# A change to a kernel

A Trainium2 kernel in raw Bass. Each change is traced through the code before it is run; then its result is given, and at the end why.

## The inputs

From the reference program:

~~~python
kernel_name = 'mk_lm_tower_d2_tok_ids512_r4_a0b03f'
~~~

The reference program's inputs, by name, type and shape:

~~~text
x: int32 [4, 512]
itok_BS_0_4999: int32 [4, 512]
fside_BS_numeric_value: float32 [4, 512]
mask_BS_i1_0: int32 [4, 512]
L0_tok_event_table: float32 [5000, 128]
L0_tok_value_table: float32 [1250, 128]
L0_tok_w1: float32 [1, 64]
L0_tok_b1: float32 [64]
L0_tok_w2: float32 [64, 128]
L0_tok_b2: float32 [128]
L0_attn_Wq: float32 [128, 128]
L0_attn_bq: float32 [128]
L0_attn_Wk: float32 [128, 128]
L0_attn_bk: float32 [128]
L0_attn_Wv: float32 [128, 128]
L0_attn_bv: float32 [128]
L0_attn_Wo: float32 [128, 128]
L0_attn_bo: float32 [128]
L0_ffn_Wq: float32 [128, 1024]
L0_ffn_bq: float32 [1024]
L0_ffn_keys: float32 [8, 2, 64, 64]
L0_ffn_w_down: float32 [4096, 128]
L0_ffn_w_up: float32 [4096, 128]
L1_attn_w_q: float32 [128, 512]
L1_attn_w_k: float32 [128, 512]
L1_attn_w_v: float32 [128, 512]
L1_attn_w_out: float32 [512, 128]
L1_attn_b_out: float32 [128]
L1_ffn_gate_weight: float32 [128, 16]
L1_ffn_w1: float32 [16, 128, 128]
L1_ffn_b1: float32 [16, 128]
L1_ffn_w2: float32 [16, 128, 128]
L1_ffn_b2: float32 [16, 128]
~~~

## The kernel

This version passes the check below. Parts that the changes do not touch are left out, as marked.

~~~python
import concourse.bass as bass
from concourse import mybir
from contextlib import ExitStack
def tower(nc, x_idx, val_idx, num_rows, mask_idx, event_table, value_table, tok_w1, tok_b1, tok_w2b2,
          a0_wqkv, a0_bqkv, a0_wo, a0_bo, pk_wqT, pk_bq, pk_keys, pk_down, pk_up,
          a1_wq, a1_wk, a1_wv, a1_wo, a1_bo, moe_gate, moe_w1, moe_b1, moe_w2, moe_b2, out):
    F32, F16, F32R = mybir.dt.float32, mybir.dt.float16, mybir.dt.float32r
    I32, U32, U16 = mybir.dt.int32, mybir.dt.uint32, mybir.dt.uint16
    ALU, ACT, AX = mybir.AluOpType, mybir.ActivationFunctionType, mybir.AxisListType
    ds = bass.ds
    P = 128
    B, S, D = 4, 512, 128
    TPB = S // P
    NT = B * TPB
    EPS = 1e-5
    HD = tok_w1.shape[0]
    H = 8
    UNITS = H * TPB
    DH0 = D // H
    AUG = 32
    HPG = P // AUG
    DH1 = 64
# ... lines 23 to 25 left out
    HALF = P // 2
# ... lines 27 to 29 left out
    P_UNIT = 1024.0
    NG = NV // 4
# ... lines 32 to 40 stand in the diff
            return ctx.enter_context(nc.sbuf_tensor(name, shape, dt))
        def sem(name):
            return ctx.enter_context(nc.semaphore(name))
        bank = [ctx.enter_context(nc.psum_tensor(f"bank{i}", [P, 512], F32))[:, :] for i in range(2)]
        quad = ctx.enter_context(nc.psum_tensor("quad", [P, 4, 512], F32))
        bank += [quad[:, i, :] for i in range(4)]
        bank += [ctx.enter_context(nc.psum_tensor(f"bank{i}", [P, 512], F32))[:, :] for i in (6, 7)]
        uvpT16 = bank[7].bitcast(F16)[:, 256:256 + 4 * P].rearrange("p (n t) -> p n t", n=4)
        h = sb("h", [P, NT * D])
        ident = sb("ident", [P, P])
        ones = sb("ones", [P, P])
        mhalf = sb("mhalf", [P, TPB * H])
        phalf = sb("phalf", [P, TPB * H])
        def h_tile(t):
            return h[:, ds(t * D, D)]
# ... lines 56 to 59 left out
        xn = sb("xn", [P, TPB, D])
        xnT = sb("xnT", [P, S])
        w2b2 = sb("w2b2", [HD + 1, D])
        bo0 = sb("bo0", [1, D])
        bo1 = sb("bo1", [1, D])
        gate_w = sb("gate_w", [P, NE])
        b1e = sb("b1e", [P, NE])
# ... lines 67 to 74 stand in the diff
        wu = wu_t[:].rearrange("p (v d) -> p v d", v=NV)
        class Scope:
            def __init__(self):
                self.stack = ExitStack()
            def sb(self, name, shape, dt=F32):
                return self.stack.enter_context(nc.sbuf_tensor(name, shape, dt))
            def close(self):
                self.stack.close()
        class AttentionMemory:
            def __init__(self, n, sc, k_parts):
                self.qT = sc.sb(n + "_qT", [P, H, S], F32R)
                self.kT = sc.sb(n + "_kT", [P, k_parts, H, S], F32R)
                self.v = sc.sb(n + "_v", [P, TPB, H, P], F32R)
                self.eT = sc.sb(n + "_eT", [P, 2, 2, TPB, S], F32R)
                self.e = sc.sb(n + "_e", [P, 3, S])
                self.en = sc.sb(n + "_en", [P, 3, S])
                self.negmax = sc.sb(n + "_negmax", [P, 4])
                self.rowsum = sc.sb(n + "_rowsum", [P, 4])
                self.rrec = sc.sb(n + "_rrec", [P, 4])
        num_b, tanhT = wd_t[0:HD, 0:B * S], wd_t[0:HD + 1, B * S:2 * B * S]
        ev_rows, vv_rows = wu_t[:, 0:NT * D], wu_t[:, NT * D:2 * NT * D]
        idx_e = sb("idx_e", [P, NT], I32)
        idx_v = sb("idx_v", [P, NT], I32)
        mask_i = sb("mask_i", [P, NT], I32)
        mask_f = sb("mask_f", [P, NT])
# ... lines 100 to 118 stand in the diff
        vals_t = sC.sb("vals", [P, NV * P])
        vals = vals_t[:].rearrange("p (v t) -> p v t", v=NV)
# ... lines 121 to 159 left out
        mD = AttentionMemory("a1", sD, 2)
        oT1 = sD.sb("oT1", [P, H, S])
# ... lines 162 to 176 left out
        affT = sE.sb("affT", [P, S])[:]
        work = sE.sb("work", [P, S])[:]
        gT = sE.sb("gT", [P, S])[:]
        gN = sE.sb("gN", [P, S])[:]
        top8 = sE.sb("top8", [P, 8])
# ... lines 182 to 188 stand in the diff
        tanh_done, emb_ps, h_ready = sem("tanh_done"), sem("emb_ps"), sem("h_ready")
        out_dma = sem("out_dma")
        class LN:
            def __init__(self, n):
# ... lines 193 to 195 left out
                self.ps = sem(n + "_xnT_in_psum")
                self.sb = sem(n + "_xnT_in_sbuf")
        lnB, lnC, lnD, lnE = LN("lnB"), LN("lnC"), LN("lnD"), LN("lnE")
        class ATT:
            def __init__(self, n, mem, oT, group, scale):
                self.mem, self.oT, self.group, self.scale = mem, oT, group, scale
                self.groups = H // group
                self.qk = sem(n + "_logits_in_psum")
                self.mx = sem(n + "_max_ready")
                self.ex = sem(n + "_exp_done")
                self.rc = sem(n + "_sum_inverted")
                self.nr = sem(n + "_exp_normalised")
                self.tr = sem(n + "_expT_in_psum")
                self.hi = sem(n + "_expT_hi")
                self.lo = sem(n + "_expT_lo")
                self.pv = sem(n + "_pv_done")
# ... lines 212 to 223 stand in the diff
        sc_ps, sc_sb, idx_rdy, i8e_rdy = sem("scores_in_psum"), sem("scores_in_sbuf"), sem("first_indices"), sem("indices_expanded")
        best, pexp, uvp_rdy = sem("best_ready"), sem("pexp"), sem("uvp_ready")
# ... lines 226 to 229 left out
        lg_ps, lg_exp_in, lg_exp, aff_rdy = sem("gate_in_psum"), sem("gate_exp_in"), sem("gate_exp"), sem("aff_ready")
        affT_ps, affT_sb, gT_rdy, gN_ps, gN_rdy = sem("affT_in_psum"), sem("affT_in_sbuf"), sem("gT_ready"), sem("gN_in_psum"), sem("gN_ready")
# ... lines 232 to 237 stand in the diff
            sp.dma_start(idx_e[:], x_idx).then_inc(ld_idx, 16)
            sp.dma_start(idx_v[:], val_idx).then_inc(ld_idx, 16)
            sp.dma_start(mask_i[:], mask_idx).then_inc(ld_tok, 16)
            sp.dma_start(num_b, num_rows.partition_broadcast(HD)).then_inc(ld_tok, 16)
# ... lines 242 to 255 stand in the diff
            sp.dma_start(wu_t[:], pk_up).then_inc(ld_exp, 16)
            sp.wait_ge(a0.add, B)
            sp.dma_start(vals_t[:, 0:1024], pk_wqT).then_inc(ld_pk, 16)
            sp.dma_start(vals_t[:, 1024:2048], pk_keys).then_inc(ld_pk, 16)
            sp.wait_ge(relu_rdy, NT * NV // IG)
            sp.dma_start(wq1, a1_wq).then_inc(ld_a1, 16)
            sp.dma_start(wk1, a1_wk).then_inc(ld_a1, 16)
            sp.dma_start(wv1, a1_wv).then_inc(ld_a1, 16)
            sp.wait_ge(ffn_add, NT)
            sp.dma_start(wo1[:], a1_wo.rearrange("p (h d) -> p h d", h=H)).then_inc(ld_wo1, 16)
            sp.dma_start(w1_flat, moe_w1).then_inc(ld_moe, 16)
            sp.dma_start(w2_flat, moe_w2).then_inc(ld_moe, 16)
            for n, b in enumerate((1, 2, 3, 0)):
                sp.wait_ge(seq_done, n + 1)
                sp.dma_start(out[b].rearrange("(j p) d -> p j d", p=P),
                             h[:, b * S:(b + 1) * S].rearrange("p (j d) -> p j d", j=TPB)).then_inc(out_dma, 16)
            sp.wait_ge(out_dma, 16 * B)
        @block.gpsimd
        def _(pool):
            nc.gpsimd.memset(ident[:], 0.0)
            nc.gpsimd.memset(ones[:], 1.0)
            nc.gpsimd.memset(mhalf[:], -0.5)
            nc.gpsimd.memset(phalf[:], 0.5)
# ... lines 279 to 293 stand in the diff
            def normalise(a, b):
                m = a.mem
                for s in range(UNITS):
                    pool.wait_ge(a.rc, b * UNITS + s + 1)
                    if s >= 3:
                        pool.wait_ge(a.tr, b * UNITS + s - 2)
# ... lines 300 to 318 stand in the diff
            nc.gpsimd.iota(iota8[:], [[1, TOP], [0, HK]], base=0, channel_multiplier=0,
                           allow_small_or_imprecise_dtypes=True)
            nc.gpsimd.tensor_copy(ident16[:], ident[:])
            nc.gpsimd.memset(psp[:], 0.0)
            nc.gpsimd.memset(ones_r[:].bitcast(F32), 1.0).then_inc(consts, 1)
            def weigh_second(t):
                for n, (c, k, slot) in enumerate(((0, 0, 2), (0, 1, 0), (1, 1, 1), (2, 1, 0), (3, 1, 1))):
# ... lines 326 to 342 left out
        def _(act):
            def copy_xnT(ln, i, n=S, src=None, dst=None):
                act.wait_ge(ln.ps, i + 1)
                nc.scalar.copy(xnT[:, 0:n] if dst is None else dst,
                               bank[7][:, 0:n]).then_inc(ln.sb, 1)
            def attention(a, b, next_ln=None):
                m = a.mem
                def exp(s):
# ... lines 351 to 353 left out
                    nc.scalar.activation(m.e[:, s % 3, :], bank[LOGITS[s % 3]][:, :], ACT.Exp,
                                         bias=m.negmax[:, s % 4:s % 4 + 1],
                                         accum_out=m.rowsum[:, s % 4:s % 4 + 1]).then_inc(a.ex, 1)
                def expT_hi(s):
                    hd, j = s // TPB, s % TPB
# ... lines 359 to 363 left out
                def outT(g):
                    act.wait_ge(a.pv, b * UNITS + TPB * a.group * (g + 1))
                    nc.scalar.copy(a.oT[:, g, :], bank[4 + g % 2]).then_inc(a.ots, 1)
                for s in range(UNITS + 9):
                    if s < UNITS:
                        exp(s)
                    if 0 <= s - 3 < UNITS:
# ... lines 371 to 374 left out
                    if s == UNITS + 4 and next_ln is not None:
                        copy_xnT(next_ln, b + 1)
            act.wait_ge(ld_tok, 80)
# ... lines 378 to 415 stand in the diff
            act.wait_ge(kb_zero, 1)
            for n in range(2):
                act.wait_ge(kw_ps, n + 3)
                nc.scalar.copy(keyb[0:1, n * 512:(n + 1) * 512], bank[2 + n][0:1, :]).then_inc(kw_sb, 1)
            def copy_xnT_tile(t):
                copy_xnT(lnC, t, P, dst=xnT_tile(t))
# ... lines 422 to 546 left out
        def _(dve):
            V = nc.vector
            def ln_stats(ln, first, n):
                for j in range(n):
                    V.bn_stats(stats[:, j, :], h_tile(first + j))
                dve.drain()
                for j in range(n):
                    V.bn_aggr(mv[:, j, :], stats[:, j, :])
                dve.drain()
                V.tensor_scalar(veps[:, 0:n], mv[:, 0:n, 1], EPS, None, ALU.add).then_inc(ln.var, 1)
            def ln_scale(ln, i, first, n):
                if ln is lnE and i:
                    dve.wait_ge(ln.ps, i)
                dve.wait_ge(ln.rstd, i + 1)
                for j in range(n):
                    last = V.tensor_scalar(xn[:, j, :], h_tile(first + j), mv[:, j, 0:1], rstd[:, j:j + 1],
                                           ALU.subtract, ALU.mult)
                last.then_inc(ln.xn, 1)
            def layer_norm(ln, i, first, n):
                ln_stats(ln, first, n)
                ln_scale(ln, i, first, n)
            def attention(a, b, next_ln=None):
                m = a.mem
                def rowmax(s):
                    dve.wait_ge(a.qk, b * UNITS + s + 1)
                    V.tensor_reduce(m.negmax[:, s % 4:s % 4 + 1], bank[LOGITS[s % 3]][:, :], AX.X, ALU.max,
                                    negate=True).then_inc(a.mx, 1)
# ... lines 574 to 578 left out
                def expT_lo(s):
                    hd, j = s // TPB, s % TPB
                    dve.wait_ge(a.hi, b * UNITS + s + 1)
                    part = m.eT[:, hd % 2, :, :, j * P:(j + 1) * P]
                    V.tensor_tensor(part[:, 1], bank[2 + s % 2].rearrange("p (c n) -> p c n", c=TPB),
                                    part[:, 0].bitcast(F32), ALU.subtract).then_inc(a.lo, 1)
                for s in range(UNITS + 4):
# ... lines 586 to 589 left out
                    if 0 <= s - 4 < UNITS:
                        expT_lo(s - 4)
                    if s == UNITS and next_ln is not None:
                        ln_stats(next_ln, (b + 1) * TPB, TPB)
                    if s == UNITS + 2 and next_ln is not None:
                        ln_scale(next_ln, b + 1, (b + 1) * TPB, TPB)
            def residual(a, b):
# ... lines 597 to 692 stand in the diff
            def half_max(t):
# ... lines 694 to 902 left out
        def _(pe):
            mm, tp = nc.tensor.matmul, nc.tensor.transpose
            def transpose_xn(ln, i, n=TPB):
                pe.wait_ge(ln.xn, i + 1)
                for j in range(n):
                    last = tp(bank[7][:, j * P:(j + 1) * P], xn[:, j, :], ident[:])
                last.then_inc(ln.ps, 1)
            def attention(a, b, logits, next_ln=None):
# ... lines 911 to 918 left out
                def pv(s):
                    hd, c = s // TPB, s % TPB
# ... lines 921 to 930 left out
                for s in range(UNITS + 8):
# ... lines 932 to 939 left out
                    if s == UNITS + 3 and next_ln is not None:
                        transpose_xn(next_ln, b + 1)
            def project(a, b, wo, bo):
                pe.wait_ge(a.ots, b * a.groups + a.groups)
                for j in range(TPB):
                    dst = bank[6][:, j * D:(j + 1) * D]
                    for g in range(a.groups):
# ... lines 947 to 997 stand in the diff
            for k, lhs in enumerate((wqT_s, bqb_s)):
                for q in range(2):
                    for n in range(H // 2):
                        hd = q * (H // 2) + n
                        last = mm(bank[2 * k + q][:, n * P:(n + 1) * P], lhs[:, hd, :], keys_s[:, hd, :],
# ... lines 1003 to 1006 left out
            pe.wait_ge(consts, 2)
            pe.wait_ge(ld_exp, 32)
            def scores(t, inner_done):
# ... lines 1010 to 1018 left out
                for q in range(2):
                    span = slice(q * 512, (q + 1) * 512)
# ... lines 1021 to 1173 left out
    P, H, NK = 128, 8, 64
# ... lines 1175 to 1222 left out
~~~

## The check

Each version is built for the chip and then run in the instruction-level simulator with its race detector on. The run must end, and the outputs must be finite and agree with the reference within bounds. A version can fail by a data race, a semaphore race, a deadlock, NaN or inf, wrong values, a read of memory that it has not written, or a refusal by the build. The simulator fills memory that was never written with NaN and refuses most reads of bytes that still belong to an earlier tile. The race detector takes semaphore waits and drains, with what follows from them, as order. Queue order serves between TensorE's matmuls and transposes, except in the row-tile case below; on another engine it does not order a compute instruction's write after an earlier compute instruction's read, whatever the distance. It also counts as data races, when nothing orders them, two engines on one PSUM bank and 32-partition quadrant, reads included; two matmuls from different row tiles of one tiling mode into one bank and quadrant; and two Pool instructions in which different Q7 cores both read or both write the same 16 partitions, the cores being counted from each operand's start partition. A wait on an engine's compute instruction covers its earlier compute instructions. Most reads of SBUF or PSUM bytes last written under another tensor's name are refused, padding included.

## Change 1, to the kernel above

~~~diff
--- before.py
+++ after.py
@@ -32,9 +32,11 @@
     IG = 4
     NE, CAP = 16, S // 16 * 2
     EP = 32
-    EMB = (0, 4, 5, 6)
     VD, VP = GP - 1, GP + 1
     LOGITS = (0, 1, 6)
+    NU0 = B * UNITS
+    PAIRS, SLOTS = H // 2, 6
+    VB = HPG * (P + AUG)
     GATED = 9
     with ExitStack() as ctx:
         def sb(name, shape, dt=F32):
@@ -67,8 +69,10 @@
         b2e = sb("b2e", [P, D])
         bq_s = sb("bq_s", [P, H])
         wo0 = sb("wo0", [P, H // HPG, D])
-        wqkv0 = sb("wqkv0", [P, 3 * D])
-        bqkv0 = sb("bqkv0", [P, 3 * D])
+        qkv_wb = sb("qkv_wb", [P, 2, 4 * D])
+        q_mean = sb("q_mean", [P, 2, H])
+        wqkv0, bqkv0 = qkv_wb[:, 0, :], qkv_wb[:, 1, :]
+        half_mask = sb("half_mask", [P, 1])
         wd_t = sb("wd", [P, NV * P])
         wu_t = sb("wu", [P, NV * D])
         wd = wd_t[:].rearrange("p (v u) -> p v u", v=NV)
@@ -100,19 +104,27 @@
         w1c = sb("w1c", [HD, 1])
         b1c = sb("b1c", [HD, 1])
         sB = Scope()
-        mB = AttentionMemory("a0", sB, 1)
+        qT0 = sB.sb("a0_qT", [P, SLOTS, S], F32R)
+        kT0 = sB.sb("a0_kT", [P, SLOTS, 2, S], F32R)
+        v0 = sB.sb("a0_v", [P, 2, TPB * H // HPG, VB], F32R)
+        eT0 = sB.sb("a0_eT", [P, 2, 2, TPB, S], F32R)
+        e0 = sB.sb("a0_e", [P, 3, S])
+        en0 = sB.sb("a0_en", [P, 3, S])
+        negmax0 = sB.sb("a0_negmax", [P, 4])
+        rowsum0 = sB.sb("a0_rowsum", [P, 4])
+        rrec0 = sB.sb("a0_rrec", [P, 4])
         oT0 = sB.sb("oT0", [P, H // HPG, S])
-        qkv0 = sB.sb("qkv0", [P, TPB, 3 * D])
-        q_aug = sB.sb("q_aug", [P, TPB * H, AUG])
-        k_aug = sB.sb("k_aug", [P, TPB * H, AUG])
-        q_st = sB.sb("q_st", [P, TPB * H, 4, AUG])
-        k_st = sB.sb("k_st", [P, TPB * H, 2, 2, AUG])
+        qkv0 = sB.sb("qkv0", [P, TPB, 4 * D])
+        q_aug = sB.sb("q_aug", [P, TPB, H, 2, AUG])
+        k_aug = sB.sb("k_aug", [P, TPB, H, 2, AUG])
+        sq0 = sB.sb("sq0", [P, 2, TPB, D])
         st0 = sB.sb("st0", [P, 12, TPB, H])
-        dev, dev2, k2, q2 = [q_st[:, :, n, 0:DH0].rearrange("p (j h) d -> p j h d", j=TPB) for n in range(4)]
-        q4 = qkv0[:, :, 0:D].rearrange("p j (h d) -> p j h d", h=H)
-        k4 = qkv0[:, :, D:2 * D].rearrange("p j (h d) -> p j h d", h=H)
-        qa = q_aug[:].rearrange("p (j h) a -> p j h a", j=TPB)
-        ka = k_aug[:].rearrange("p (j h) a -> p j h a", j=TPB)
+        dev2, k2 = [sq0[:, n].rearrange("p j (h d) -> p j h d", h=H) for n in range(2)]
+        q2 = k2
+        q4, k4, dev = [qkv0[:, :, n * D:(n + 1) * D].rearrange("p j (h d) -> p j h d", h=H) for n in (0, 1, 3)]
+        qa, ka = q_aug[:, :, :, 0, :], k_aug[:, :, :, 0, :]
+        def v0_diag(n, part):
+            return v0[:, n % 2].rearrange("p (j g) (a r) -> p j g a r", j=TPB, a=HPG)[:, :, :, :, part * DH0:(part + 1) * DH0]
         sB.close()
         sC = Scope()
         relu_in_t = sC.sb("relu_in", [P, 2, NV, P])
@@ -182,7 +194,7 @@
         hidT = sE.sb("hidT", [P, 2, S])
         y0 = sE.sb("y0", [P, NE, S])
         sE.close()
-        consts, v_zero = sem("consts_ready"), sem("v0_cleared")
+        consts = sem("consts_ready")
         ld_idx, ld_tok, ld_a0, ld_pk, ld_exp = sem("ld_idx"), sem("ld_tok"), sem("ld_a0"), sem("ld_pk"), sem("ld_exp")
         ld_a1, ld_moe = sem("ld_a1"), sem("ld_moe")
         gath = [sem(f"rows_gathered{b}") for b in range(B)]
@@ -212,12 +224,15 @@
                 self.ots = sem(n + "_outT_in_sbuf")
                 self.proj = sem(n + "_projected")
                 self.add = sem(n + "_h_added")
-        a0, a1 = ATT("a0", mB, oT0, HPG, 1.0), ATT("a1", mD, oT1, 1, DH1 ** -0.5)
+        a0, a1 = ATT("a0", None, oT0, HPG, 1.0), ATT("a1", mD, oT1, 1, DH1 ** -0.5)
+        v_zero0, ld_qkv = sem("v0_blocks_cleared"), sem("ld_qkv")
         qkv_ps, qkv_sb = sem("qkv_in_psum"), sem("qkv_in_sbuf")
-        squares, dev_rdy, k_aug_rdy = sem("squares"), sem("q_centred"), sem("k_aug_ready")
-        sig2, sigma, nf, enf, aug = sem("q_var"), sem("q_sigma"), sem("q_nf"), sem("q_exp_nf"), sem("aug_ready")
-        st_hi, st_lo, v0_hi, v0_lo = sem("stack_hi"), sem("stack_lo"), sem("v0_hi"), sem("v0_lo")
-        augT_ps, augT_act, augT_dve = sem("augT_in_psum"), sem("augT_by_act"), sem("augT_by_dve")
+        wdev_rdy, ka_copied, sq_k, sq_dev, sq_q = (sem("centred_weights"), sem("k_copied"), sem("k_squares"),
+                                                  sem("dev_squares"), sem("q_squares"))
+        k_sum, k_dup, sig2, sigma = sem("k_aug_ready"), sem("k_aug_doubled"), sem("q_var"), sem("q_sigma")
+        nf, enf, q_rdy, q_dup = sem("q_nf"), sem("q_exp_nf"), sem("q_aug_ready"), sem("q_aug_doubled")
+        v0_hi, v0_lo = sem("v0_hi"), sem("v0_lo")
+        augT_ps, augT_hi, augT_lo = sem("augT_in_psum"), sem("augT_hi"), sem("augT_lo")
         p1_ps, p1_hi, p1_lo = sem("proj1_in_psum"), sem("proj1_hi"), sem("proj1_lo")
         bq_b, kw_ps, kw_sb, kb_lo = sem("bq_spread"), sem("keyw_in_psum"), sem("keyw_in_sbuf"), sem("keyb_lo")
         kb_zero = sem("keyb_cleared")
@@ -232,6 +247,10 @@
         hid_ps, hid_sb, y_ps, y_add, b2_ps = sem("hid_in_psum"), sem("hid_ready"), sem("y_in_psum"), sem("y_added"), sem("b2_in_psum")
         seq_done = sem("sequence_done")
         y0_sb, ld_wo1 = sem("y0_in_sbuf"), sem("ld_wo1")
+        def qkv_bank(n, j):
+            return 7 if n else j
+        def chunk_bank(n, u):
+            return (7, 7, 7, 7, 7, 4, 7, 4)[u] if n else (4, 5, 6, 7, 0, 1, 2, 3)[u]
         block = ctx.enter_context(nc.Block())
         @block.sync
         def _(sp):
@@ -242,14 +261,14 @@
             sp.dma_start(w1c[:], tok_w1).then_inc(ld_tok, 16)
             sp.dma_start(b1c[:], tok_b1).then_inc(ld_tok, 16)
             sp.dma_start(w2b2[:], tok_w2b2).then_inc(ld_tok, 16)
+            sp.dma_start(wqkv0[:, 0:3 * D], a0_wqkv).then_inc(ld_qkv, 16)
+            sp.dma_start(bqkv0[:, 0:3 * D], a0_bqkv.partition_broadcast(P)).then_inc(ld_qkv, 16)
             sp.dma_start(bo0[:], a0_bo).then_inc(ld_a0, 16)
             sp.dma_start(bo1[:], a1_bo).then_inc(ld_a1, 16)
             sp.dma_start(gate_w[:], moe_gate).then_inc(ld_moe, 16)
             sp.dma_start(b1e[:], moe_b1).then_inc(ld_moe, 16)
             sp.dma_start(bq_s[:], pk_bq).then_inc(ld_pk, 16)
             sp.dma_start(b2e[:], moe_b2).then_inc(ld_moe, 16)
-            sp.dma_start(wqkv0[:], a0_wqkv).then_inc(ld_a0, 16)
-            sp.dma_start(bqkv0[:], a0_bqkv.partition_broadcast(P)).then_inc(ld_a0, 16)
             sp.dma_start(wo0[:], a0_wo.rearrange("p (g d) -> p g d", g=H // HPG)).then_inc(ld_a0, 16)
             sp.wait_ge(h_ready, B)
             sp.dma_start(wd_t[:], pk_down).then_inc(ld_exp, 16)
@@ -279,15 +298,18 @@
             pool.drain()
             nc.gpsimd.affine_select(out=ident[:], in_=ident[:], compare_op=ALU.not_equal, fill=1.0, base=0,
                                     pattern=[[-1, P]], channel_multiplier=1).then_inc(consts, 1)
-            def gather(b):
-                for t in range(b * TPB, (b + 1) * TPB):
-                    for rows, idx, table in ((ev_rows, idx_e, event_table), (vv_rows, idx_v, value_table)):
-                        nc.gpsimd.indirect_dma_start(
-                            out=rows[:, t * D:(t + 1) * D], out_offset=None, in_=table,
-                            in_offset=bass.IndirectOffsetOnAxis(ap=idx[:, t:t + 1].bitcast(U32), axis=0)).then_inc(gath[b], 16)
+            def gather_rows(t, rows, idx, table):
+                nc.gpsimd.indirect_dma_start(
+                    out=rows[:, t * D:(t + 1) * D], out_offset=None, in_=table,
+                    in_offset=bass.IndirectOffsetOnAxis(ap=idx[:, t:t + 1].bitcast(U32), axis=0)).then_inc(gath[t // TPB], 16)
+            def gather_event(t):
+                gather_rows(t, ev_rows, idx_e, event_table)
+            def gather_value(t):
+                gather_rows(t, vv_rows, idx_v, value_table)
             pool.wait_ge(ld_idx, 32)
-            gather(0)
-            gather(1)
+            for t in range(TPB):
+                gather_event(t)
+                gather_value(t)
             def rstd_step(ln, i, n):
                 pool.wait_ge(ln.var, i + 1)
                 nc.gpsimd.tensor_tensor(rstd[:, 0:n], veps[:, 0:n], mhalf[:, 0:n], ALU.pow).then_inc(ln.rstd, 1)
@@ -300,19 +322,44 @@
                     nc.gpsimd.tensor_tensor(m.en[:, s % 3, :], m.e[:, s % 3, :],
                                             m.rrec[:, s % 4:s % 4 + 1].to_broadcast([P, S]),
                                             ALU.mult).then_inc(a.nr, 1)
-            def powers0(b):
-                rstd_step(lnB, b, TPB)
-                if isinstance(b, int) and b == 0:
-                    gather(2)
-                    gather(3)
-                pool.wait_ge(sig2, b + 1)
-                nc.gpsimd.tensor_tensor(st0[:, 2], st0[:, 1], phalf[:].rearrange("p (j h) -> p j h", j=TPB),
-                                        ALU.pow).then_inc(sigma, 1)
-            powers0(0)
-            with pool.Fori(0, B - 1) as b:
-                normalise(a0, b)
-                powers0(b + 1)
-            normalise(a0, B - 1)
+            def heads0_pool(n, L):
+                if L == 4:
+                    rstd_step(lnB, n, TPB)
+                if L == 17:
+                    pool.wait_ge(k_sum, n + 1)
+                    pool.wait_ge(ka_copied, n + 1)
+                    nc.gpsimd.tensor_copy(k_aug[:, :, :, 1, 0:DH0 + 2], k_aug[:, :, :, 0, 0:DH0 + 2]).then_inc(k_dup, 1)
+                if 18 <= L < 18 + TPB:
+                    j = L - 18
+                    if j == 0:
+                        pool.wait_ge(sig2, n + 1)
+                    nc.gpsimd.tensor_tensor(st0[:, 2, j], st0[:, 1, j], phalf[:, 0:H], ALU.pow).then_inc(sigma, 1)
+                if n == 0 and 20 <= L < 24:
+                    gather_event(TPB + L - 20)
+                if L == 25:
+                    pool.wait_ge(q_rdy, n + 1)
+                    nc.gpsimd.tensor_copy(q_aug[:, :, :, 1, 0:DH0 + 2], q_aug[:, :, :, 0, 0:DH0 + 2]).then_inc(q_dup, 1)
+                if n == 0 and 26 <= L < 30:
+                    gather_value(TPB + L - 26)
+            def normalise0(s):
+                pool.wait_ge(a0.rc, s + 1)
+                if s >= 3:
+                    pool.wait_ge(a0.tr, s - 2)
+                nc.gpsimd.tensor_tensor(en0[:, s % 3, :], e0[:, s % 3, :], rrec0[:, s % 4:s % 4 + 1].to_broadcast([P, S]),
+                                        ALU.mult).then_inc(a0.nr, 1)
+            for L in range(32):
+                heads0_pool(0, L)
+            for s in range(NU0):
+                normalise0(s)
+                b, L = s // UNITS, s % UNITS
+                if b + 1 < B:
+                    heads0_pool(b + 1, L)
+                if b + 2 < B and L >= 16:
+                    t = (b + 2) * TPB + (L - 16) // 4
+                    if L % 4 == 0:
+                        gather_event(t)
+                    if L % 4 == 2:
+                        gather_value(t)
             pool.wait_ge(a0.add, B)
             nc.gpsimd.iota(iota_u[:], [[1, NU], [0, 2]], base=0, channel_multiplier=0,
                            allow_small_or_imprecise_dtypes=True)
@@ -378,38 +425,70 @@
             for b in range(B):
                 nc.scalar.activation(tanhT[0:HD, b * S:(b + 1) * S], num_b[:, b * S:(b + 1) * S], ACT.Tanh,
                                      bias=b1c[:, 0:1], scale=w1c[:, 0:1]).then_inc(tanh_done, 1)
-            def heads0(b):
-                act.wait_ge(qkv_sb, b * TPB + TPB)
-                nc.scalar.square(k2, k4).then_inc(squares, 1)
-                nc.scalar.copy(ka[:, :, :, 0:DH0], k4)
-                act.wait_ge(dev_rdy, b + 1)
-                nc.scalar.square(dev2, dev).then_inc(squares, 1)
-                nc.scalar.square(q2, q4).then_inc(squares, 1)
-                act.drain()
-                act.wait_ge(k_aug_rdy, b + 1)
-                nc.scalar.copy(k_st[:, :, :, 0, :].bitcast(F32R), k_aug[:].unsqueeze(2).to_broadcast([P, TPB * H, 2, AUG])).then_inc(st_hi, 1)
-                act.wait_ge(v_zero, 1)
-                for a in range(HPG):
-                    last = nc.scalar.copy(mB.v[:, :, a:H:HPG, a * AUG:a * AUG + DH0],
-                                          qkv0[:, :, 2 * D:].rearrange("p j (g a d) -> p j g a d", a=HPG, d=DH0)[:, :, :, a, :])
-                last.then_inc(v0_hi, 1)
-                for n in range(H):
-                    act.wait_ge(augT_ps, b * 2 * H + n + 1)
-                    nc.scalar.copy(mB.kT[:, 0, n, :], bank[n % 4][:, :]).then_inc(augT_act, 1)
-                    if n == 3:
-                        act.wait_ge(nf, b + 1)
-                        nc.scalar.activation(st0[:, 6], st0[:, 5], ACT.Exp, scale=-1.0).then_inc(enf, 1)
-                act.wait_ge(aug, b + 1)
-                nc.scalar.copy(q_st[:, :, 0:2, :].bitcast(F32R), q_aug[:].unsqueeze(2).to_broadcast([P, TPB * H, 2, AUG])).then_inc(st_hi, 1)
-                for n in range(0, H, 2):
-                    act.wait_ge(augT_ps, b * 2 * H + H + n + 1)
-                    nc.scalar.copy(mB.qT[:, n, :], bank[n % 4][:, :]).then_inc(augT_act, 1)
-            copy_xnT(lnB, 0)
-            heads0(0)
-            with act.Fori(0, B - 1) as b:
-                attention(a0, b, lnB)
-                heads0(b + 1)
-            attention(a0, B - 1)
+            def heads0_act(n, L):
+                if L == 8:
+                    if n:
+                        act.wait_ge(qkv_ps, n * TPB)
+                    copy_xnT(lnB, n)
+                if L == 17:
+                    act.wait_ge(qkv_sb, (n + 1) * TPB)
+                    if n:
+                        act.wait_ge(augT_ps, n * 2 * PAIRS)
+                    nc.scalar.copy(ka[:, :, :, 0:DH0], k4).then_inc(ka_copied, 1)
+                    nc.scalar.square(k2, k4).then_inc(sq_k, 1)
+                    nc.scalar.square(dev2, dev).then_inc(sq_dev, 1)
+                if L == 19:
+                    act.wait_ge(k_sum, n + 1)
+                    nc.scalar.square(q2, q4).then_inc(sq_q, 1)
+                if L == 18:
+                    act.wait_ge(v_zero0, 1)
+                    if n >= 2:
+                        act.wait_ge(a0.pv, (n - 1) * UNITS)
+                    for j in range(TPB):
+                        last = nc.scalar.copy(v0_diag(n, 0)[:, j],
+                                              qkv0[:, j, 2 * D:3 * D].rearrange("p (g a d) -> p g a d", a=HPG, d=DH0))
+                    last.then_inc(v0_hi, 1)
+                if L == 24:
+                    act.wait_ge(nf, n + 1)
+                    nc.scalar.activation(st0[:, 6], st0[:, 5], ACT.Exp, scale=-1.0).then_inc(enf, 1)
+                for u, at in enumerate((20, 22, 24, 26, 28, 29, 30, 31)):
+                    if L == at:
+                        c = n * PAIRS + u % PAIRS
+                        act.wait_ge(augT_ps, n * 2 * PAIRS + u + 1)
+                        if c >= SLOTS:
+                            act.wait_ge(a0.qk, 8 * (c - SLOTS + 1))
+                        dst = kT0[:, c % SLOTS, 0, :] if u < PAIRS else qT0[:, c % SLOTS, :]
+                        nc.scalar.copy(dst, bank[chunk_bank(n, u)][:, :]).then_inc(augT_hi, 1)
+            def exp0(s):
+                act.wait_ge(a0.mx, s + 1)
+                if s >= 3:
+                    act.wait_ge(a0.nr, s - 2)
+                nc.scalar.activation(e0[:, s % 3, :], bank[LOGITS[s % 3]][:, :], ACT.Exp, bias=negmax0[:, s % 4:s % 4 + 1],
+                                     accum_out=rowsum0[:, s % 4:s % 4 + 1]).then_inc(a0.ex, 1)
+            def expT_hi0(s):
+                hd, j = s // TPB, s % TPB
+                act.wait_ge(a0.tr, s + 1)
+                if j == 0 and hd >= 2:
+                    act.wait_ge(a0.pv, TPB * (hd - 1))
+                nc.scalar.copy(eT0[:, hd % 2, 0, :, j * P:(j + 1) * P],
+                               bank[2 + s % 2].rearrange("p (c n) -> p c n", c=TPB)).then_inc(a0.hi, 1)
+            def outT0(g):
+                act.wait_ge(a0.pv, TPB * HPG * (g + 1))
+                if g >= 2:
+                    act.wait_ge(a0.proj, (g - 2) // 2 + 1)
+                nc.scalar.copy(oT0[:, g % 2, :], bank[4 + g % 2]).then_inc(a0.ots, 1)
+            for L in range(32):
+                heads0_act(0, L)
+            for s in range(NU0 + 9):
+                if s < NU0:
+                    exp0(s)
+                if 0 <= s - 3 < NU0:
+                    expT_hi0(s - 3)
+                if s - 8 > 0 and (s - 8) % (TPB * HPG) == 0:
+                    outT0((s - 8) // (TPB * HPG) - 1)
+                b, L = s // UNITS, s % UNITS
+                if b + 1 < B:
+                    heads0_act(b + 1, L)
             for n in range(2):
                 act.wait_ge(kw_ps, n + 1)
                 nc.scalar.copy(keyw[:, n * 512:(n + 1) * 512], bank[n][:, :]).then_inc(kw_sb, 1)
@@ -597,96 +676,141 @@
                 dve.wait_ge(a.proj, b + 1)
                 V.tensor_tensor(h[:, ds(b * S, S)], h[:, ds(b * S, S)], bank[6], ALU.add).then_inc(a.add, 1)
             V.memset(tanhT[HD:HD + 1, :], 1.0).then_inc(tanh_done, 1)
+            dve.wait_ge(ld_tok, 80)
+            V.tensor_copy(mask_f[:], mask_i[:])
             V.memset(q_aug[:], 0.0)
             V.memset(k_aug[:], 0.0)
-            V.memset(mB.v[:].bitcast(F32), 0.0).then_inc(v_zero, 1)
+            V.memset(half_mask[:], 0.0)
             dve.drain()
             V.memset(ka[:, :, :, DH0 + 1:DH0 + 2], 1.0)
-            dve.wait_ge(ld_tok, 80)
-            V.tensor_copy(mask_f[:], mask_i[:])
+            for q in (1, 3):
+                V.memset(half_mask[q * AUG:(q + 1) * AUG, :], -1.0)
+            dve.wait_ge(ld_qkv, 32)
+            q_cols = qkv_wb[:, :, 0:D].rearrange("p w (h d) -> p w h d", h=H)
+            V.tensor_reduce(q_mean[:], q_cols, AX.X, ALU.add)
             dve.drain()
+            V.tensor_scalar(q_mean[:], q_mean[:], 1.0 / DH0, None, ALU.mult)
+            dve.drain()
+            V.tensor_tensor(qkv_wb[:, :, 3 * D:4 * D].rearrange("p w (h d) -> p w h d", h=H), q_cols,
+                            q_mean[:].unsqueeze(3).to_broadcast([P, 2, H, DH0]), ALU.subtract).then_inc(wdev_rdy, 1)
+            V.memset(v0[:].bitcast(F32), 0.0).then_inc(v_zero0, 1)
             def embed(b):
                 span = slice(b * S, (b + 1) * S)
-                dve.wait_ge(emb_ps, b + 1)
-                V.tensor_tensor(h[:, span].rearrange("p (j d) -> p j d", j=TPB),
-                                bank[EMB[b]][:, :].rearrange("p (j d) -> p j d", j=TPB),
-                                mask_f[:, b * TPB:(b + 1) * TPB].unsqueeze(2).to_broadcast([P, TPB, D]), ALU.mult)
                 dve.wait_ge(gath[b], 16 * 2 * TPB)
                 V.tensor_tensor(ev_rows[:, span], ev_rows[:, span], vv_rows[:, span], ALU.add)
                 dve.drain()
-                V.tensor_tensor(h[:, span], h[:, span], ev_rows[:, span], ALU.add).then_inc(h_ready, 1)
-                dve.drain()
-            def heads0(b, before=None):
+                dve.wait_ge(emb_ps, b + 1)
+                for j in range(TPB):
+                    t = b * TPB + j
+                    last = V.scalar_tensor_tensor(h_tile(t), bank[7][:, j * D:(j + 1) * D], mask_f[:, t:t + 1],
+                                                  ev_rows[:, t * D:(t + 1) * D], ALU.mult, ALU.add)
+                last.then_inc(h_ready, 1)
+                dve.drain()
+            def heads0_dve(n, L):
                 def wide(s):
                     return st0[:, s].unsqueeze(3).to_broadcast([P, TPB, H, DH0])
+                if L == 3:
+                    embed(n)
+                if L == 4:
+                    ln_stats(lnB, n * TPB, TPB)
+                if L == 6:
+                    if n:
+                        dve.wait_ge(lnB.ps, n)
+                    ln_scale(lnB, n, n * TPB, TPB)
                 for j in range(TPB):
-                    dve.wait_ge(qkv_ps, b * TPB + j + 1)
-                    V.tensor_tensor(qkv0[:, j, :], bank[j][:, 0:3 * D], bqkv0[:], ALU.add).then_inc(qkv_sb, 1)
-                if before is not None:
-                    residual(a0, before)
-                else:
-                    embed(1)
-                dve.drain()
-                V.tensor_reduce(st0[:, 0], q4, AX.X, ALU.add)
-                dve.drain()
-                V.tensor_scalar(st0[:, 0], st0[:, 0], 1.0 / DH0, None, ALU.mult)
-                dve.wait_ge(squares, 3 * b + 1)
-                V.tensor_reduce(ka[:, :, :, DH0], k2, AX.X, ALU.add).then_inc(k_aug_rdy, 1)
-                dve.drain()
-                V.tensor_tensor(dev, q4, wide(0), ALU.subtract).then_inc(dev_rdy, 1)
-                dve.drain()
-                V.tensor_reduce(st0[:, 3], dev, AX.X, ALU.add, apply_absolute_value=True)
-                dve.wait_ge(squares, 3 * b + 2)
-                V.tensor_reduce(st0[:, 1], dev2, AX.X, ALU.add)
-                dve.drain()
-                V.tensor_scalar(st0[:, 1], st0[:, 1], 1.0 / DH0, EPS, ALU.mult, ALU.add).then_inc(sig2, 1)
-                dve.wait_ge(squares, 3 * b + 3)
-                V.tensor_reduce(st0[:, 8], q2, AX.X, ALU.add)
-                dve.wait_ge(st_hi, 2 * b + 1)
-                V.tensor_tensor(k_st[:, :, :, 1, :].bitcast(F32R), k_aug[:].unsqueeze(2).to_broadcast([P, TPB * H, 2, AUG]),
-                                k_st[:, :, :, 0, :], ALU.subtract).then_inc(st_lo, 1)
-                dve.wait_ge(v0_hi, b + 1)
-                for a in range(HPG):
-                    lo = a * AUG + DH0
-                    last = V.tensor_tensor(mB.v[:, :, a:H:HPG, lo:lo + DH0],
-                                           qkv0[:, :, 2 * D:].rearrange("p j (g a d) -> p j g a d", a=HPG, d=DH0)[:, :, :, a, :],
-                                           mB.v[:, :, a:H:HPG, lo - DH0:lo].bitcast(F32), ALU.subtract)
-                last.then_inc(v0_lo, 1)
-                if before is None:
-                    embed(2)
-                    embed(3)
-                dve.wait_ge(sigma, b + 1)
-                V.tensor_scalar(st0[:, 4], st0[:, 2], EPS, None, ALU.add)
-                dve.drain()
-                V.reciprocal(st0[:, 4], st0[:, 4])
-                dve.drain()
-                V.tensor_tensor(st0[:, 5], st0[:, 3], st0[:, 4], ALU.mult).then_inc(nf, 1)
-                dve.wait_ge(enf, b + 1)
-                V.tensor_scalar(st0[:, 7], st0[:, 6], 1.0, None, ALU.add)
-                dve.drain()
-                V.reciprocal(st0[:, 7], st0[:, 7])
-                dve.drain()
-                V.tensor_scalar(st0[:, 10], st0[:, 7], 2.0, DH0 ** -0.5, ALU.mult, ALU.add)
-                V.tensor_scalar(qa[:, :, :, DH0], st0[:, 7], -1.0, None, ALU.mult)
-                dve.drain()
-                V.tensor_tensor(qa[:, :, :, DH0 + 1], qa[:, :, :, DH0], st0[:, 8], ALU.mult)
-                V.tensor_tensor(qa[:, :, :, 0:DH0], q4, wide(10), ALU.mult)
-                dve.drain()
-                V.engine_nop().then_inc(aug, 1)
-                dve.wait_ge(st_hi, 2 * b + 2)
-                V.tensor_tensor(q_st[:, :, 2:4, :].bitcast(F32R), q_aug[:].unsqueeze(2).to_broadcast([P, TPB * H, 2, AUG]),
-                                q_st[:, :, 0:2, :], ALU.subtract).then_inc(st_lo, 1)
-                for n in range(1, H, 2):
-                    dve.wait_ge(augT_ps, b * 2 * H + H + n + 1)
-                    V.tensor_copy(mB.qT[:, n, :], bank[n % 4][:, :]).then_inc(augT_dve, 1)
-            embed(0)
-            layer_norm(lnB, 0, 0, TPB)
-            heads0(0)
-            with dve.Fori(0, B - 1) as b:
-                attention(a0, b, lnB)
-                heads0(b + 1, b)
-            attention(a0, B - 1)
-            residual(a0, B - 1)
+                    if L == 10 + 2 * j:
+                        dve.wait_ge(qkv_ps, n * TPB + j + 1)
+                        if n and j == 0:
+                            dve.wait_ge(v0_hi, n)
+                        V.tensor_tensor(qkv0[:, j, :], bank[qkv_bank(n, j)][:, :], bqkv0, ALU.add).then_inc(qkv_sb, 1)
+                if L == 17:
+                    dve.drain()
+                    V.tensor_reduce(st0[:, 3], dev, AX.X, ALU.add, apply_absolute_value=True)
+                if L == 18:
+                    dve.wait_ge(sq_k, n + 1)
+                    if n:
+                        dve.wait_ge(augT_ps, n * 2 * PAIRS)
+                    V.tensor_reduce(ka[:, :, :, DH0], k2, AX.X, ALU.add).then_inc(k_sum, 1)
+                if L == 19:
+                    dve.wait_ge(sq_dev, n + 1)
+                    V.tensor_reduce(st0[:, 1], dev2, AX.X, ALU.add)
+                    dve.drain()
+                    V.tensor_scalar(st0[:, 1], st0[:, 1], 1.0 / DH0, EPS, ALU.mult, ALU.add).then_inc(sig2, 1)
+                if L == 20:
+                    dve.wait_ge(sq_q, n + 1)
+                    V.tensor_reduce(st0[:, 8], q2, AX.X, ALU.add)
+                    dve.wait_ge(v0_hi, n + 1)
+                    for j in range(TPB):
+                        last = V.tensor_tensor(v0_diag(n, 1)[:, j], qkv0[:, j, 2 * D:3 * D].rearrange("p (g a d) -> p g a d", a=HPG, d=DH0),
+                                               v0_diag(n, 0)[:, j].bitcast(F32), ALU.subtract)
+                    last.then_inc(v0_lo, 1)
+                if L == 24:
+                    dve.wait_ge(sigma, (n + 1) * TPB)
+                    V.tensor_scalar(st0[:, 4], st0[:, 2], EPS, None, ALU.add)
+                    dve.drain()
+                    V.reciprocal(st0[:, 4], st0[:, 4])
+                    dve.drain()
+                    V.tensor_tensor(st0[:, 5], st0[:, 3], st0[:, 4], ALU.mult).then_inc(nf, 1)
+                if L == 25:
+                    dve.wait_ge(enf, n + 1)
+                    V.tensor_scalar(st0[:, 7], st0[:, 6], 1.0, None, ALU.add)
+                    dve.drain()
+                    V.reciprocal(st0[:, 7], st0[:, 7])
+                    dve.drain()
+                    V.tensor_scalar(st0[:, 10], st0[:, 7], 2.0, DH0 ** -0.5, ALU.mult, ALU.add)
+                    V.tensor_scalar(qa[:, :, :, DH0], st0[:, 7], -1.0, None, ALU.mult)
+                    dve.drain()
+                    V.tensor_tensor(qa[:, :, :, DH0 + 1], qa[:, :, :, DH0], st0[:, 8], ALU.mult)
+                    V.tensor_tensor(qa[:, :, :, 0:DH0], q4, wide(10), ALU.mult)
+                    dve.drain()
+                    V.engine_nop().then_inc(q_rdy, 1)
+                for u, at in enumerate((21, 23, 25, 27, 29, 30, 31, 32)):
+                    if L == at:
+                        c = n * PAIRS + u % PAIRS
+                        dve.wait_ge(augT_hi, n * 2 * PAIRS + u + 1)
+                        src = bank[chunk_bank(n, u)][:, :]
+                        if u < PAIRS:
+                            V.tensor_tensor(kT0[:, c % SLOTS, 1, :], src, kT0[:, c % SLOTS, 0, :].bitcast(F32),
+                                            ALU.subtract).then_inc(augT_lo, 1)
+                        else:
+                            part = qT0[:, c % SLOTS, :]
+                            V.scalar_tensor_tensor(part, part.bitcast(F32), half_mask[:, 0:1], src,
+                                                   ALU.mult, ALU.add).then_inc(augT_lo, 1)
+            def rowmax0(s):
+                dve.wait_ge(a0.qk, s + 1)
+                V.tensor_reduce(negmax0[:, s % 4:s % 4 + 1], bank[LOGITS[s % 3]][:, :], AX.X, ALU.max,
+                                negate=True).then_inc(a0.mx, 1)
+            def invert0(s):
+                dve.wait_ge(a0.ex, s + 1)
+                if s >= 4:
+                    dve.wait_ge(a0.nr, s - 3)
+                V.reciprocal(rrec0[:, s % 4:s % 4 + 1], rowsum0[:, s % 4:s % 4 + 1]).then_inc(a0.rc, 1)
+            def expT_lo0(s):
+                hd, j = s // TPB, s % TPB
+                dve.wait_ge(a0.hi, s + 1)
+                part = eT0[:, hd % 2, :, :, j * P:(j + 1) * P]
+                V.tensor_tensor(part[:, 1], bank[2 + s % 2].rearrange("p (c n) -> p c n", c=TPB),
+                                part[:, 0].bitcast(F32), ALU.subtract).then_inc(a0.lo, 1)
+            def residual0(b):
+                dve.wait_ge(a0.proj, b + 1)
+                V.tensor_tensor(h[:, b * S:(b + 1) * S], h[:, b * S:(b + 1) * S], bank[5], ALU.add).then_inc(a0.add, 1)
+            for L in range(33):
+                heads0_dve(0, L)
+            for s in range(NU0 + 4):
+                if s < NU0:
+                    rowmax0(s)
+                if 0 <= s - 1 < NU0:
+                    invert0(s - 1)
+                if 0 <= s - 4 < NU0:
+                    expT_lo0(s - 4)
+                b, L = s // UNITS, s % UNITS
+                if L == 0 and 0 < b < B:
+                    heads0_dve(b, 32)
+                if b + 1 < B:
+                    heads0_dve(b + 1, L)
+                if L == 13 and b:
+                    residual0(b - 1)
+            residual0(B - 1)
             dve.drain()
             dve.wait_ge(ld_pk, 48)
             V.tensor_copy(bqb_s, bq_s[:].unsqueeze(2).to_broadcast([P, H, P])).then_inc(bq_b, 1)
@@ -947,51 +1071,109 @@
                         mm(dst, a.oT[:, g, j * P:(j + 1) * P], wo(g), start=(g == 0), stop=False)
                     last = mm(dst, ones[0:1, :], bo, start=False, stop=True)
                 last.then_inc(a.proj, 1)
+            def logits0(s):
+                hd, j = s % UNITS // TPB, s % TPB
+                c, rows = s // UNITS * PAIRS + hd // 2, slice(hd % 2 * (P // 2), (hd % 2 + 1) * (P // 2))
+                if s % (2 * TPB) == 0:
+                    pe.wait_ge(augT_lo, s // UNITS * 2 * PAIRS + PAIRS + hd // 2 + 1)
+                if s >= 3:
+                    pe.wait_ge(a0.ex, s - 2)
+                for part in range(2):
+                    last = mm(bank[LOGITS[s % 3]][:, :], qT0[rows, c % SLOTS, j * P:(j + 1) * P], kT0[rows, c % SLOTS, part, :],
+                              start=(part == 0), stop=(part == 1))
+                last.then_inc(a0.qk, 1)
+            def expT0(s):
+                pe.wait_ge(a0.nr, s + 1)
+                if s >= 2:
+                    pe.wait_ge(a0.lo, s - 1)
+                for c in range(TPB):
+                    last = tp(bank[2 + s % 2][:, c * P:(c + 1) * P], en0[:, s % 3, c * P:(c + 1) * P], ident[:])
+                last.then_inc(a0.tr, 1)
+            def pv0(s):
+                hd, c = s // TPB, s % TPB
+                g, a = hd // HPG, hd % HPG
+                b = s // UNITS
+                if c == 0:
+                    pe.wait_ge(a0.lo, TPB * (hd + 1))
+                if s % UNITS == 0:
+                    pe.wait_ge(v0_lo, b + 1)
+                    if b:
+                        pe.wait_ge(augT_lo, (b + 1) * 2 * PAIRS)
+                if s % UNITS == UNITS // 2 and b:
+                    pe.wait_ge(a0.add, b)
+                if s % (TPB * HPG) == 0 and g >= 2:
+                    pe.wait_ge(a0.ots, g - 1)
+                for part in range(2):
+                    last = mm(bank[4 + g % 2], v0[:, b % 2, c * 2 + g % 2, a * P:(a + 1) * P], eT0[:, hd % 2, part, c, :],
+                              start=(a == 0 and c == 0 and part == 0),
+                              stop=(a == HPG - 1 and c == TPB - 1 and part == 1))
+                last.then_inc(a0.pv, 1)
+            def project0(b):
+                pe.wait_ge(a0.ots, 2 * (b + 1))
+                for j in range(TPB):
+                    dst = bank[5][:, j * D:(j + 1) * D]
+                    for g in range(2):
+                        mm(dst, oT0[:, g, j * P:(j + 1) * P], wo0[:, g, :], start=(g == 0), stop=False)
+                    last = mm(dst, ones[0:1, :], bo0[:], start=False, stop=True)
+                last.then_inc(a0.proj, 1)
+            def heads0_pe(n, L):
+                if L == 2:
+                    if n:
+                        pe.wait_ge(augT_lo, n * 2 * PAIRS - 1)
+                    for j in range(TPB):
+                        last = mm(bank[7][:, j * D:(j + 1) * D], tanhT[:, n * S + j * P:n * S + (j + 1) * P], w2b2[:],
+                                  start=True, stop=True)
+                    last.then_inc(emb_ps, 1)
+                if L == 8:
+                    if n == 0:
+                        pe.wait_ge(consts, 1)
+                    pe.wait_ge(h_ready, n + 1)
+                    transpose_xn(lnB, n)
+                for j in range(TPB):
+                    if L == 10 + 2 * j:
+                        if j == 0:
+                            pe.wait_ge(lnB.sb, n + 1)
+                            if n == 0:
+                                pe.wait_ge(wdev_rdy, 1)
+                        elif n:
+                            pe.wait_ge(qkv_sb, n * TPB + j)
+                        mm(bank[qkv_bank(n, j)][:, :], xnT[:, j * P:(j + 1) * P], wqkv0, start=True, stop=True).then_inc(qkv_ps, 1)
+                for u, at in enumerate((21, 23, 25, 27, 29, 30, 31, 32)):
+                    if L == at:
+                        if u == 0:
+                            pe.wait_ge(k_dup, n + 1)
+                            pe.wait_ge(qkv_sb, (n + 1) * TPB)
+                        if u == PAIRS:
+                            pe.wait_ge(q_dup, n + 1)
+                        if n and u:
+                            pe.wait_ge(augT_lo, n * 2 * PAIRS + (u if u <= PAIRS else u - 1))
+                        if n and chunk_bank(n, u) == 4:
+                            pe.wait_ge(a0.ots, 2 * (n - 1) + 1)
+                        src = k_aug if u < PAIRS else q_aug
+                        for j in range(TPB):
+                            last = tp(bank[chunk_bank(n, u)][:, j * P:(j + 1) * P],
+                                      src[:, j, u % PAIRS * 2:u % PAIRS * 2 + 2].rearrange("p h r a -> p (h r a)"), ident[:])
+                        last.then_inc(augT_ps, 1)
             pe.wait_ge(ld_tok, 80)
+            pe.wait_ge(ld_a0, 32)
             pe.wait_ge(tanh_done, B + 1)
-            for b in range(B):
-                for j in range(TPB):
-                    last = mm(bank[EMB[b]][:, j * D:(j + 1) * D], tanhT[:, b * S + j * P:b * S + (j + 1) * P], w2b2[:],
-                              start=True, stop=True)
-                last.then_inc(emb_ps, 1)
-            pe.wait_ge(consts, 1)
-            pe.wait_ge(ld_a0, 64)
-            def logits0(s):
-                hd, j = s // TPB, s % TPB
-                mm(bank[LOGITS[s % 3]][:, :], mB.qT[:, hd, j * P:(j + 1) * P], mB.kT[:, 0, hd, :],
-                   start=True, stop=True).then_inc(a0.qk, 1)
-            def project0(b):
-                project(a0, b, lambda g: wo0[:, g, :], bo0[:])
-            def heads0(b, before=None):
-                pe.wait_ge(lnB.sb, b + 1)
-                for j in range(TPB):
-                    mm(bank[j][:, 0:3 * D], xnT[:, j * P:(j + 1) * P], wqkv0[:], start=True, stop=True).then_inc(qkv_ps, 1)
-                if before is not None:
-                    project0(before)
-                pe.wait_ge(qkv_sb, b * TPB + TPB)
-                for n in range(2 * H):
-                    if n % H == 0:
-                        pe.wait_ge(st_lo, 2 * b + n // H + 1)
-                    if n >= 4:
-                        if n - 4 < H or n % 2 == 0:
-                            pe.wait_ge(augT_act, b * 12 + (n - 3 if n - 4 < H else H + (n - 4 - H) // 2 + 1))
-                        else:
-                            pe.wait_ge(augT_dve, b * 4 + (n - 4 - H) // 2 + 1)
-                    for j in range(TPB):
-                        row = j * H + n % H
-                        src = q_st[:, row, :, :].rearrange("p q a -> p (q a)") if n >= H else \
-                            k_st[:, row, :, :, :].rearrange("p q r a -> p (q r a)")
-                        last = tp(bank[n % 4][:, j * P:(j + 1) * P], src, ident[:])
-                    last.then_inc(augT_ps, 1)
-                pe.wait_ge(v0_lo, b + 1)
-                pe.wait_ge(augT_act, b * 12 + 12)
-                pe.wait_ge(augT_dve, b * 4 + 4)
-            transpose_xn(lnB, 0)
-            heads0(0)
-            with pe.Fori(0, B - 1) as b:
-                attention(a0, b, logits0, lnB)
-                heads0(b + 1, b)
-            attention(a0, B - 1, logits0)
+            for L in range(33):
+                heads0_pe(0, L)
+            pe.wait_ge(augT_lo, 2 * PAIRS)
+            for s in range(NU0 + 8):
+                if s < NU0:
+                    logits0(s)
+                if 0 <= s - 3 < NU0:
+                    expT0(s - 3)
+                if s >= 8:
+                    pv0(s - 8)
+                b, L = s // UNITS, s % UNITS
+                if L == 0 and 0 < b < B:
+                    heads0_pe(b, 32)
+                if b + 1 < B:
+                    heads0_pe(b + 1, L)
+                if L == 12 and b:
+                    project0(b - 1)
             project0(B - 1)
             pe.wait_ge(bq_b, 1)
             pe.wait_ge(ld_pk, 48)
~~~

### Trace

1. Diff in order.
 - Constants: EMB goes. NU0=128, PAIRS=4, SLOTS=6 and VB=640 arrive.
 - Persistent SBUF: `qkv_wb` [P,2,512], `q_mean` and `half_mask`.
 - Scope sB: six-slot `qT0`/`kT0`, double `v0`, `sq0`, doubled `q_aug`/`k_aug`.
 - Semaphores renamed; `qkv_bank` and `chunk_bank` new.
 - SP: `ld_qkv` takes two loads, `ld_a0` keeps two.
 - Pool: gathers split, `heads0_pool`, `normalise0`, no loop register.
 - ACT, DVE, PE: the Foris become 128 unrolled units, with the next sequence's head preparation interleaved by L. The residual moves from bank 6 to bank 5.

2. Space. sB bytes: 12288+24576+40960+32768+6144+6144+4096+8192+8192+8192+4096+1536+48 = 157232. Printed persistent tensors, with NV=32 (`tanhT` needs 4096 columns of `wd_t`), come to about 54000: h 8192, wd and wu 32768, qkv_wb 4096, xn and xnT 4096, the rest about 4900. The sum is near 211300 against about 212800. It fits by about 1.5 KB. NV and the small statistics tensors are in omitted lines, so this stays a residual risk.

3. Load counts. `ld_a0` is bo0+wo0 = 32, and PE waits for 32. `ld_qkv` is 32, waited by DVE; PE gets it through `wdev_rdy`. `ld_tok` is five loads = 80. Each `gath[b]` gets 8×16=128, and only 128 is waited for. gath[1] comes from the prologue's L 20–29, gath[2] and gath[3] from L≥16 with b=0,1.

4. v0 layout. Block a sits at column 160a, the window is 128a..128a+127, so the offset is 32a. For a=3 the block is 480..511 in window 384..511. No other block falls in any window. hi is at r 0:16, lo at 16:32. Index `c*2+g%2` matches "(j g)".

5. Split of q. `half_mask` is 0 on partitions 0–31 and 64–95, -1 on 32–63 and 96–127. `part*mask+src` gives q rounded in even quadrants and src-hi in odd ones. k carries hi in both copies (part 0) and lo in both (part 1). The two matmuls over 64 rows sum all four products. The operands are one PSUM tensor and SBUF at partition 0, which is legal. The memsets have a `drain` between them.

6. Bank 7 for n≥1. PE embedding waits `augT_lo >= 8n-1`; for n=1 that is 7. Chunk u=7 is on bank 3 (n-1=0) or bank 4, so bank 7 is free. DVE reads, `h_ready` releases the transposes, ACT copies, `lnB.sb` releases qkv j=0, and each later j waits `qkv_sb`. Chunk 0 waits `qkv_sb (n+1)*4`. Chunk 6 waits 8n+5, covering u=4, the previous bank 7 user.

7. Bank 4. Does u=5 hit group 2b? It waits `a0.ots >= 2(n-1)+1`, exactly that group's evacuation. u=7 waits 8n+6, so DVE has read u=5. The next group starts at `s % UNITS == 0` with `augT_lo >= (b+1)*8`. Closed by that wait.

8. Bank 5. `project0(b-1)` at L=12 waits ots 2b; DVE adds at L=13. The odd group at unit 16 of b waits `a0.add >= b`. `outT0(g)` waits proj (g-2)//2+1 before rewriting `oT0`. The last one, g=7, comes at s=136, inside NU0+9.

9. Prologue banks. For n=0 the chunks use 4,5,6,7,0,1,2,3. Banks 0–3 wait for qkv_sb 4, and `augT_lo >= 8` precedes the first logits. Row tiles: heads alternate rows 0:64 and 64:128, but a logits bank returns only after `a0.ex >= s-2`, so no open pair shares a bank.

10. Slots. Chunk c≥6 waits `a0.qk >= 8(c-5)`. c=6 needs 8 (chunk 0 = units 0–7), c=15 needs 80 (chunk 9 = units 72–79). DVE's write follows `augT_hi`, so it inherits the order.

11. Write-after-read on head buffers.
 - `qkv0` at n: ACT's squares and v copy are covered by `sq_q` waited earlier and `v0_hi >= n`. DVE's own q4 read at L=25 is followed by a drain.
 - `k2` shared with `q2`: ACT waits `k_sum` before overwriting. At the next n, `qkv_sb` covers DVE's L=20 read.
 - `k_aug`: ACT and DVE both wait `augT_ps >= 8n`, and PE's wait on `k_dup` and `q_dup` puts Pool's reads behind that too.
 - st0: row 1 is rewritten after `sigma >= 4n`, row 2 after `sig2`, row 5 after `enf`, row 6 after `nf`; the others have drains between.
 - v0 at n≥2 waits `a0.pv >= 32(n-1)`, the last reader of n-2.
 - xnT waits `qkv_ps >= 4n`; xn waits `lnB.ps >= n`.

12. Softmax ring. e0 waits nr of unit s-3. en0 waits tr of s-3. rrec0 waits nr of s-4. negmax0 is covered since qk(s) follows ex(s-3). rowsum0 is covered by nr(s-3), which follows the inversion of s-4 too. eT0 waits pv 4(hd-1). Banks 2 and 3 wait lo of unit s-2.

13. Deadlock suspicion: ACT at L=20 waits for chunk 0, which PE transposes at L=21. PE iteration 21 needs ex of unit 18, nr of 18 (DVE iteration 19), lo of 16 (DVE iteration 20, needing hi of 16 from ACT 19) and `k_dup` (Pool 17). None needs ACT's L=20 head work. At L=31, ACT waits for PE's s=32(b+1): nr 29, lo of unit 27 (DVE 31, from hi in ACT 30), augT_lo 8n+6 (DVE 30, from ACT 29). All are earlier. DVE L=6 needs Pool L=4, which needs DVE 5. DVE L=24 needs Pool 21, which needs DVE 22. No cycle. In the prologue ACT L=24 needs nf, and DVE reaches L=24 after hi 2, from ACT L=22.

14. Leaving the phase. Loading `wd_t`/`wu_t` waits `h_ready 4`, after every embedding read. `vals_t` and Pool's iotas wait `a0.add B`. PE waits `bq_b`, which follows `residual0(B-1)`. Centred q comes from centred weights and bias, which is the same algebra and only rounds differently.

15. Weighing. No printed race, cycle or wrong index appears. The riskiest access is chunk 5/7 in bank 4 between two accumulation groups, closed by `pe.wait_ge(a0.ots, 2 * (n - 1) + 1)` and `pe.wait_ge(augT_lo, (b + 1) * 2 * PAIRS)`. What remains is the tight space total. The forecast is a pass.

Verdict before the run: it passes the check (chance of passing: 84 in 100).

### Result

The version passed the check. It also gave the right result on a Trainium2 chip.

## Why change 1 passed

A near version failed with a semaphore race:

~~~text
SemaphoreRace: DVE (I-3470) waits for semaphore $103 ld_a0 >= 32, which can be met by SP (I-59) (incremented it to 16), SP (I-60) (incremented it to 32) and also by SP (I-61) (incremented it to 48), SP (I-67) (incremented it to 64): on hardware the wait may pass after either.
~~~

From that version to this one:

~~~diff
--- before.py
+++ after.py
@@ -226,5 +226,5 @@
                 self.add = sem(n + "_h_added")
         a0, a1 = ATT("a0", None, oT0, HPG, 1.0), ATT("a1", mD, oT1, 1, DH1 ** -0.5)
-        v_zero0 = sem("v0_blocks_cleared")
+        v_zero0, ld_qkv = sem("v0_blocks_cleared"), sem("ld_qkv")
         qkv_ps, qkv_sb = sem("qkv_in_psum"), sem("qkv_in_sbuf")
         wdev_rdy, ka_copied, sq_k, sq_dev, sq_q = (sem("centred_weights"), sem("k_copied"), sem("k_squares"),
@@ -262,6 +262,6 @@
             sp.dma_start(b1c[:], tok_b1).then_inc(ld_tok, 16)
             sp.dma_start(w2b2[:], tok_w2b2).then_inc(ld_tok, 16)
-            sp.dma_start(wqkv0[:, 0:3 * D], a0_wqkv).then_inc(ld_a0, 16)
-            sp.dma_start(bqkv0[:, 0:3 * D], a0_bqkv.partition_broadcast(P)).then_inc(ld_a0, 16)
+            sp.dma_start(wqkv0[:, 0:3 * D], a0_wqkv).then_inc(ld_qkv, 16)
+            sp.dma_start(bqkv0[:, 0:3 * D], a0_bqkv.partition_broadcast(P)).then_inc(ld_qkv, 16)
             sp.dma_start(bo0[:], a0_bo).then_inc(ld_a0, 16)
             sp.dma_start(bo1[:], a1_bo).then_inc(ld_a1, 16)
@@ -686,5 +686,5 @@
             for q in (1, 3):
                 V.memset(half_mask[q * AUG:(q + 1) * AUG, :], -1.0)
-            dve.wait_ge(ld_a0, 32)
+            dve.wait_ge(ld_qkv, 32)
             q_cols = qkv_wb[:, :, 0:D].rearrange("p w (h d) -> p w h d", h=H)
             V.tensor_reduce(q_mean[:], q_cols, AX.X, ALU.add)
@@ -1136,5 +1136,4 @@
                             if n == 0:
                                 pe.wait_ge(wdev_rdy, 1)
-                                pe.wait_ge(ld_a0, 64)
                         elif n:
                             pe.wait_ge(qkv_sb, n * TPB + j)
@@ -1157,4 +1156,5 @@
                         last.then_inc(augT_ps, 1)
             pe.wait_ge(ld_tok, 80)
+            pe.wait_ge(ld_a0, 32)
             pe.wait_ge(tanh_done, B + 1)
             for L in range(33):
~~~

The easiest place to break was the new early read of the attention weights by DVE. In the kernel before the change only PE waited on `ld_a0`, for 64, the total of its four loads. DVE reached `bqkv0` later, behind `qkv_ps`.

The change makes DVE centre the weights before any projection, so it needs two of those four loads. The near version kept all four on `ld_a0` and had DVE wait for 32. The message names SP I-59 and I-60 as the expected increments. It says I-61 and I-67 can meet the wait too; by issue order these are likely the `bo0` and `wo0` loads.

The skill's DMA page says that completion is not FIFO per issuing engine, and that a later DMA's increments can fill the count. A value of 32 out of 64 therefore does not say which data landed. `V.tensor_reduce(q_mean[:], q_cols, AX.X, ALU.add)` could then read missing weights on a chip (not run).

Here `wqkv0` and `bqkv0` alone increment `ld_qkv`, and `dve.wait_ge(ld_qkv, 32)` asks for its whole total. `ld_a0` keeps two loads, and `pe.wait_ge(ld_a0, 32)` asks for all of them. PE gets the weights through `wdev_rdy`.

The trace in hindsight. The forecast was right.

Step 3 decided the point that the near version failed on. It counted `ld_qkv` at 32, `ld_a0` at 32, `ld_tok` at 80 and each `gath[b]` at 128, each the full total of the increments, which the waits ask for. It did not say why a partial total would be unsafe. Step 15 put the main risk in bank 4 instead; step 7 closes that with values that recount correctly.

The space sum in step 2 rested on omitted lines, `NV` among them. The result settles that doubt, since the kernel built. It also settles the cycles examined in step 13.

To carry over. When a change makes an engine need only some of the DMA loads that share a semaphore, check that every increment its wait does not count is ordered after the wait or after the increments that it counts; otherwise the value does not identify which loads have landed.
